# A change to a kernel

A Trainium2 kernel in Tile. Each change is traced through the code before it is run; then its result is given, and at the end why.

## The inputs

From the reference program:

~~~python
kernel_name = 'mk_adj_resnorm_d4_adj_64_5ca39a'
~~~

The reference program's inputs, by name, type and shape:

~~~text
x: float32 [8, 2048, 64]
adj: float32 [2048, 2048]
L0_gnn_embedding: float32 [2048, 16]
L0_gnn_weight: float32 [16, 3, 64, 64]
L0_gnn_bias: float32 [16, 64]
L1_gnn_H: float32 [2048, 64]
L1_gnn_W: float32 [64, 64]
L1_gnn_W_ind: float32 [64, 64]
L1_gnn_a_node: float32 [64]
L1_gnn_a_gn: float32 [64]
L1_gnn_a_ge: float32 [64]
L1_gnn_fcW: float32 [64, 128]
L1_gnn_fcb: float32 [128]
L1_gnn_av: float32 [128]
L2_gnn_weight_self: float32 [64, 64]
L2_gnn_weight_neighbor: float32 [64, 64]
L2_gnn_bias: float32 [64]
L3_gnn_W: float32 [64, 64]
~~~

## The kernel

This version passes the check below. Parts that the changes do not touch are left out, as marked.

~~~python
from contextlib import ExitStack, contextmanager
from functools import partial
import concourse.bass as bass
from concourse import mybir
import concourse.tile as tile
from concourse.masks import make_identity
from concourse._compat import with_exitstack
F32 = mybir.dt.float32
F32R = mybir.dt.float32r
AF = mybir.ActivationFunctionType
ALU = mybir.AluOpType
AX = mybir.AxisListType
PSUM = bass.MemoryType.PSUM
DRAM = bass.MemoryType.DRAM
B, N, C, E, D, K, J = 8, 2048, 64, 64, 16, 3, 128
P = 128
NT = N // P
NQ, QW = 4, 512
NP = B // 2
BC = B * C
# ... lines 21 to 26 left out
    def __init__(self, tiles, per=1):
        self.tiles, self.per = tiles, per
# ... lines 29 to 68 left out
):
# ... lines 70 to 83 left out
    cols_of = {
# ... lines 85 to 97 left out
    def layernorm(ln, r, dst, name, swap=False, mhalf=None):
# ... lines 99 to 104 left out
        sq = ln([P, BC], "sq", f"sq_{name}")
        nc.scalar.activation(sq, r, AF.Square, scale=C ** -0.5)
        var = ln([P, B], "var", f"var_{name}")
        nc.vector.tensor_reduce(var, b_view(sq), AX.X, ALU.add)
        rstd = ln([P, B], "rstd", f"rstd_{name}")
# ... lines 110 to 164 left out
    def program_order():
        traced = nc.cur_bb.bb.instructions
        before = traced[-1]
        yield
        start = next(k for k in reversed(range(len(traced))) if traced[k] is before) + 1
        last = ordered
# ... lines 171 to 198 left out
    def lists_flag(box, tot, pm, w, an, avc):
# ... lines 200 to 202 left out
        part = box[:, NT:2 * NT + E + 3]
# ... lines 204 to 216 left out
        sq = part[0:C, NT + E + 2:NT + E + 3]
# ... lines 218 to 223 left out
        nc.tensor.matmul(tot, ones, part, start=True, stop=True)
# ... lines 225 to 369 left out
    def first_product(own, pre, rawp, mskp, y_hi, y_lo, prepare, after, bias_in, midway, own_masks):
        x_hi, x_lo = buffer(own, 0, "x_hi"), buffer(own, 1, "x_lo")
        with tc.tile_pool(name="acc0", bufs=7, space=PSUM) as ps_acc, tc.tile_pool(
            name="sm0", bufs=1, space=PSUM
        ) as ps_s:
# ... lines 375 to 390 left out
            def node_bias(step):
                et, emb_sb, bn_all, rest = bias_in
                if step == 0:
                    tr = ps_acc.tile([P, 2, P], F32, tag="acc", name="tr_et")
# ... lines 395 to 404 left out
                    bp = ps_acc.tile([P, NT // 2, C], F32, tag="acc", name=f"bp_{half}")
# ... lines 406 to 451 left out
            with program_order():
                warm = [ps_acc.tile([P, P], F32, tag="acc", name=f"warm_{k}") for k in range(2)]
# ... lines 454 to 458 left out
                for n, (q, i, kk, h) in enumerate(pieces):
                    begin(n + 2)
                    if i + h == 0:
                        accs[q] = [
                            ps_acc.tile([P, BC], F32, tag="acc", name=f"y1p_{4 * q + jj}")
# ... lines 464 to 472 left out
                    for t in range(2):
                        mt = 4 * kk + 2 * h + t
# ... lines 475 to 486 left out
                    if (i, h) == (3, 1):
                        for jj in range(4):
                            j = 4 * q + jj
                            s = cols_of["s1"][:, j:j + 1]
                            nc.scalar.activation(r_(y_hi[:, j, :]), accs[q][jj], AF.Copy, scale=s)
                            nc.vector.scalar_tensor_tensor(
                                r_(y_lo[:, j, :]), accs[q][jj], s, y_hi[:, j, :],
                                op0=ALU.mult, op1=ALU.subtract,
                            )
                for _ in steps:
                    pass
                nc.vector.tensor_scalar(cols_of["s2"], cols_of["s1"], 2.0, None, op0=ALU.mult)
                tr = ps_acc.tile([P, NP, P], F32, tag="acc", name="try1_0")
                for pr in range(NP):
                    for part in (y_hi, y_lo):
                        nc.tensor.matmul(
                            tr[:, pr, :], r_(part[:, 0, pr * P:(pr + 1) * P]), r_(ident_r),
                            start=part is y_hi, stop=part is y_lo,
                        )
                y1T = own.tile([P, NP, P], F32, tag="b0_6", name="y1T_0")
                nc.scalar.copy(y1T, tr)
                acc = ps_acc.tile([P, BC], F32, tag="acc", name="y2p_0")
                for mt in range(NT):
                    for part in (y_hi, y_lo):
                        nc.tensor.matmul(
                            acc, r_(own_masks[mt // 8][:, mt % 8, :]), r_(part[:, mt, :]),
                            start=mt == 0 and part is y_hi, stop=mt == NT - 1 and part is y_lo,
                        )
                y2 = own.tile([P, BC], F32, tag="b0_10", name="y2_0")
                nc.scalar.activation(y2, acc, AF.Copy, scale=cols_of["s2"][:, 0:1])
        return {"y1": y1T, "y2n": y2}
    @with_exitstack
    def layer1(
        stack, own, wts, fcw_sb, fcb_sb, av_sb, fcg_sb, vecs, rden, hgr, aggp, agg_st, h_sb,
        i_hi, i_lo, mask_tile, times_mask, w2_sb, bias2_sb, ps_acc, early,
    ):
        l1 = stack.enter_context(tc.tile_pool(name="fl1", bufs=1))
        S = l1.tile([P, NT, P], F32, tag="S", name="S")
        NE = 4
        agg1, nagg = (
            l1.tile([P, BC], F32, tag=f"agg{i}", name=f"agg_{i}") for i in range(2)
        )
        minus1 = l1.tile([P, 1], F32, tag="minus1", name="minus1")
        nc.gpsimd.memset(minus1, -1.0)
        mhalf = l1.tile([P, B], F32, tag="mhalf", name="mhalf")
        nc.gpsimd.memset(mhalf, -0.5)
# ... lines 533 to 538 stand in the diff
                cols = slice(q * QW, (q + 1) * QW)
                nc.sync.dma_start(pT[:, cols], lists["pT"][q])
                nc.sync.dma_start(S[:, 4 * q:4 * q + 4, :], lists["S"][q])
            stage1 = ExitStack()
            ps_tr, ps_mm = (
                stage1.enter_context(tc.tile_pool(name=n, bufs=k, space=PSUM))
                for n, k in (("ftr", 1), ("fmm", 1))
            )
            with program_order():
# ... lines 548 to 551 left out
                low = slice(64, P)
                def parts(dst, full):
                    nc.vector.tensor_copy(r_(dst), full)
                    nc.vector.tensor_tensor(r_(dst[low]), full[low], dst[low], ALU.subtract)
# ... lines 556 to 569 stand in the diff
                    nc.tensor.matmul(fc[:, h, :], fcw_sb[rs], heT[rs], start=True, stop=True)
                th = fa.tile([P, 2, QW], F32, tag="the", name="the", bufs=1)
                nc.scalar.activation(th, fc, AF.Tanh, bias=fcg_sb)
                nc.vector.scalar_tensor_tensor(
                    b_view(he), b_view(agg), -1.0,
                    vecs[:, 2, :].unsqueeze(1).to_broadcast([P, B, C]), op0=ALU.add, op1=ALU.mult,
                )
                nc.vector.tensor_reduce(sums[:, 0, :], b_view(he), AX.X, ALU.add)
# ... lines 578 to 590 stand in the diff
                ese2 = fa.tile([P, 2, B], F32, tag="ese2", name="ese2", bufs=1)
                nc.vector.tensor_copy(r_(ese2[:, 0, :]), ese)
                nc.vector.tensor_tensor(r_(ese2[:, 1, :]), ese, ese2[:, 0, :], ALU.subtract)
# ... lines 594 to 600 left out
                def reciprocals(rec, low, lo, hi):
                    nc.vector.tensor_tensor(rec, rec, low, ALU.add)
                    nc.vector.tensor_scalar(rec, rec, TINY, None, op0=ALU.max)
                    nc.vector.reciprocal(hgr[:, lo:hi, 1, :], rec)
                dn = ps_tr.tile([P, NT, 2, B], F32, tag="tr", name="dnp")
                weight_sums(dn, 0, NE)
                nc.vector.tensor_copy(sums[:, 1, :], ese)
                parts(ext, sums)
                rec = fa.tile([P, NE, B], F32, tag="rec", name="rec", bufs=1)
                nc.scalar.copy(rec, dn[:, 0:NE, 0, :])
                reciprocals(rec, dn[:, 0:NE, 1, :], 0, NE)
                dn2 = ps_mm.tile([P, NT - NE, 2, B], F32, tag="mm", name="dnp2")
                weight_sums(dn2, NE, NT)
                nc.scalar.copy(late[0], dn2)
            stage1.close()
# ... lines 616 to 628 stand in the diff
            own.tile([P, BC], F32, tag=f"b1_{t}", name=f"x2_{t}") for t in range(NT)
        ])
        ps_g = stack.enter_context(tc.tile_pool(name="fg", bufs=1, space=PSUM))
        ps_m = stack.enter_context(tc.tile_pool(name="fm", bufs=2, space=PSUM))
        ps_s = stack.enter_context(tc.tile_pool(name="fs", bufs=1, space=PSUM))
        ps_fc = stack.enter_context(tc.tile_pool(name="ff", bufs=1, space=PSUM))
        extv = ext.rearrange("p k b -> p (k b)")
        def units(j, dst):
            ahead = j < 2
            t, gps, ds, ezs = {}, [None, None], [None, None], [None, None]
            def sx():
                oh = l1.tile([P, 4, P], F32, tag="oh", name=f"oh_{j}", bufs=4)
# ... lines 641 to 653 left out
            def copy_ST():
                t["ST"] = small("ST", f"ST_{j}", (P, P), 3)
                nc.scalar.copy(t["ST"], t["sm"][:, 0:P])
            def gates():
# ... lines 658 to 668 left out
            def tau():
                gate = t["gate"]
                nc.scalar.activation(gate, gate, AF.Tanh, scale=0.5)
                sig = small("sig", f"sig_{j}", (P, 4, B))
                nc.scalar.activation(sig, gate, AF.Copy, bias=0.5, scale=0.5)
                rest = small("rest", f"rest_{j}", (P, 4, B))
# ... lines 675 to 704 left out
            def lessen(i):
                n = 2 - i
                v = by_b(gps[i][:, 0:n])
                nc.vector.tensor_tensor(v, v, per_b(t["rest"], 2 * i, n), ALU.mult)
# ... lines 709 to 712 left out
            def dp():
                t["dp"] = ps_m.tile([P, BC], F32, tag="m", name=f"dp_{j}")
                nc.tensor.matmul(t["dp"], S[:, j, :], h_sb[:, j, :], start=True, stop=False)
                nc.tensor.matmul(t["dp"], r_(t["oh"][:, 3, :]), r_(nagg), start=False, stop=True)
            def t3():
                for b in range(B):
                    bc = slice(b * C, (b + 1) * C)
                    nc.scalar.activation(
                        ds[1][:, 1, bc], t["dp"][:, bc], AF.Copy, scale=t["sig"][:, 3, b:b + 1]
# ... lines 722 to 731 left out
            def add0():
                t["g"] = row("g", f"g_{j}")
# ... lines 734 to 737 left out
            def red():
                t["mv"] = ps_m.tile([P, BC], F32, tag="m", name=f"red_{j}")
                nc.tensor.matmul(t["mv"], t["ST"], ezs[1][:, 1], start=True, stop=True)
# ... lines 741 to 743 left out
            steps = dict(
                sx=sx, ST=copy_ST, gates=gates, tau=tau, dp=dp, t3=t3, a0=add0, ga=add1, red=red, g=g
            )
            for i in range(2):
                for name, f in (
                    ("ch", gated), ("gp", gather), ("m", lessen), ("z", mix), ("exp", exp),
                    ("e", elu), ("w", weight),
# ... lines 751 to 780 stand in the diff
            nc.gpsimd.tensor_tensor(r, g, xr, ALU.add)
            yield "xg"
            th = wts.tile([P, 2, BC], F32, tag="pm", name=f"th_{j}")
            fcs = []
            for i, src in enumerate((g, ind)):
# ... lines 786 to 793 left out
                if i == 1:
                    nc.scalar.activation(th, fcs[0], AF.Tanh, bias=fcg_sb)
                    yield "th0"
                fc = ps_fc.tile([P, 2, BC], F32, tag="fc", name=f"fc_{j}_{i}")
                for h in range(2):
                    rs = slice(h * 64, (h + 1) * 64)
                    nc.tensor.matmul(fc[:, h, :], fcw_sb[rs], sT[rs], start=True, stop=True)
                fcs.append(fc)
                yield f"fc{i}"
            nc.scalar.activation(fc, fc, AF.Tanh, bias=fcb_sb)
            yield "th1"
            nc.vector.tensor_tensor(th, fc, th, ALU.subtract)
            yield "sub"
            df = ps_s.tile([P, QW], F32, tag="sm", name=f"df_{j}")
            for half in range(2):
                for h in range(2):
                    k = 2 * half + h
                    nc.tensor.matmul(
                        df[32 * k:32 * k + 32, 0:2 * P], av32,
# ... lines 813 to 815 left out
            yield "df"
            rows = small("rows", f"rows_{j}", (P, 2 * P), 1)
            nc.scalar.activation(rows, df[:, 0:2 * P], AF.Tanh, scale=0.5)
            yield "rw"
            for l in range(2):
                transpose(df[:, (2 + l) * P:(3 + l) * P], rows[:, l * P:(l + 1) * P])
            yield "rt"
            sw = small("sw", f"sw_{j}")
            nc.scalar.copy(
                sw.rearrange("p (f l h) -> p l f h", l=2, h=2),
                df[:, 2 * P:4 * P]
                .rearrange("p (l f h e) -> p l f h e", l=2, f=2, h=2)[:, :, :, :, 0],
            )
            yield "sw"
            nc.vector.scalar_tensor_tensor(
                b_view(dlt), bcast(sw), 1.0, b_view(dlt), op0=ALU.add, op1=ALU.mult
            )
            yield "mult"
            nc.vector.scalar_tensor_tensor(r, dlt, 0.5, r, op0=ALU.mult, op1=ALU.add)
# ... lines 835 to 841 left out
            yield "centre"
            sq = row("sq", f"sq_{j}")
            nc.scalar.activation(sq, r, AF.Square, scale=C ** -0.5)
            yield "sq"
            var = small("var", f"var_{j}")
            nc.vector.tensor_reduce(var, b_view(sq), AX.X, ALU.add)
            yield "var"
            nc.gpsimd.tensor_scalar(var, var, EPS, None, op0=ALU.add)
            rstd = small("rstd", f"rstd_{j}")
            nc.gpsimd.tensor_tensor(rstd, var, mhalf, ALU.pow)
            yield "rstd"
            for b in range(B):
                bc = slice(b * C, (b + 1) * C)
                nc.scalar.activation(x2[:, j, bc], r[:, bc], AF.Copy, scale=rstd[:, b:b + 1])
            yield "x2"
        xT_of = {}
        def features2(j):
            tr = ps_m.tile([P, BC], F32, tag="m", name=f"tr2_{j}")
            for pr in range(NP):
                pc = slice(pr * P, (pr + 1) * P)
                transpose(tr[:, pc], x2[:, j, pc])
            xT_of[j] = small("sT", f"xT2_{j}", (P, BC))
            nc.scalar.copy(xT_of[j], tr)
        def layer2(j):
            xT = xT_of.pop(j)
            pool, tag = ((ps_g, "g"), (ps_fc, "fc"))[j % 2]
            mm = pool.tile([P, 2, BC], F32, tag=tag, name=f"u_{j}")
            mm = mm.rearrange("p h (r c) -> p h r c", r=NP)
            for pr in range(NP):
                for h in range(2):
                    rs = slice(h * 64, (h + 1) * 64)
                    nc.tensor.matmul(
# ... lines 874 to 877 left out
                return t[:, j, :].rearrange("p (r h c) -> p h r c", h=2, c=C)
            nc.scalar.copy(r_(by_half(i_hi)), mm[:, :, :, 0:C])
            nc.vector.tensor_tensor(by_half(x2), mm[:, :, :, C:2 * C], by_half(x2), ALU.add)
# ... lines 881 to 902 stand in the diff
                if 0 <= j < NT:
                    if who is unit:
                        who[j].pop(what)()
                        continue
                    got = next(who[j])
                    assert got == what, (j, got, what)
                    done.add((what, j))
# ... lines 910 to 949 stand in the diff
            m = own.tile([P, 4, P], F32, tag=f"b0_{home}", name=f"mp_{name}_{q}")
            nc.sync.dma_start(m, masks[j][:, 4 * q:4 * q + 4, :])
            parts.append(m)
        return Parts(parts)
    def layer0(
        own, l0s, rawp, mskp, ps_acc, ps_tr, ps_p, w_sb, emb_sb, bn_all, bad, deg, y_hi, y_lo,
        layer1s, load_weights, score_weights, late_weights, begun, l0, opening,
    ):
        h_sb, wb, vecs, av_sb, pm, es, hgr, aggp, rden, early = layer1s
        (raws, msk), terms, resid, norm, srow = begun, {}, {}, {}, {}
        x1s, xTs, hss, mds, scs, isplit, mms, tr15, dens = {}, {}, {}, {}, {}, {}, {}, [], {}
        homes = {"xT": (0, 1, 2), "xs": (3,), "ihi": (4,), "hs": (5,), "hsf": (15,), "y1T": (6, 7), "r": (8, 9),
                 "y2": (10,), "y2T": (11, 12), "cs": (13, 14)}
        turn = {"y1T": 0, "y2": 0}
        def tile(tag, name, shape=(P, BC), bufs=2):
            if tag in ("srow", "mhalf"):
                return l0.tile(list(shape), F32, tag=tag, name=name, bufs=bufs)
            if tag not in homes:
                return l0s.tile(list(shape), F32, tag=tag, name=name, bufs=bufs)
            turn[tag] = turn.get(tag, -1) + 1
            home = homes[tag][turn[tag] % len(homes[tag])]
            return own.tile(list(shape), F32, tag=f"b0_{home}", name=name)
        def load_adj(j):
            raws[j] = raws.get(j) or [load_half(rawp, j, h) for h in range(2)]
            srow[j] = tile("srow", f"srow_{j}", (P, P))
            nc.sync.dma_start(srow[j], s_row[0, j * P:(j + 1) * P].partition_broadcast(P))
        def load_x(j):
            xT = tile("xT", f"xT_{j}", (P, NP, P))
            nc.sync.dma_start(xT, xt[:, :, j * P:(j + 1) * P])
            terms[j] = {"x": xT, **({} if j else opening)}
# ... lines 980 to 1059 left out
        def product(j):
            acc = ps_acc.tile([P, BC], F32, tag="acc", name=f"y2p_{j}")
# ... lines 1062 to 1080 left out
        def counted(j, i):
            dp = ps_tr.tile([P, QW], F32, tag="tr", name=f"dgp_{j}")
# ... lines 1083 to 1114 left out
        def centred(j, step):
# ... lines 1116 to 1119 left out
            else:
# ... lines 1121 to 1123 left out
                sq = tile("y2", f"sq_l0_{j}")
                nc.scalar.activation(sq, r, AF.Square, scale=C ** -0.5)
                norm[j] = sq
        def normed(j, step):
            r = resid[j]
            if step == 1:
                var = tile("var", f"var_l0_{j}", (P, B), 1)
# ... lines 1131 to 1134 left out
            else:
                rstd = tile("rstd", f"rstd_l0_{j}", (P, B), 1)
# ... lines 1137 to 1150 left out
        def half_normed(bq, step):
# ... lines 1152 to 1155 left out
                    tile("rstd", f"rstd_l0_{j}", (P, B), 1), tile("y2", f"sq_l0_{j}")
                ]
                x1s[j] = tile("x1", f"x1_{j}", bufs=1)
            s, var, rstd, sq = norm[j]
# ... lines 1160 to 1176 left out
        def half_features(bq):
            j = NT - 1
            if bq == 0:
                xTs[j] = tile("xT1", f"xT1_{j}", (P, NP, P), 1)
                tr15.append(ps_p.tile([P, 2, 2, 4 * C], F32, tag="pp", name="trx_last"))
# ... lines 1182 to 1216 left out
        def copied(j, n, what):
            if what == "sc" and j not in scs:
                scs[j] = tile("sg", f"sg_{j}", (P, B, 2), 1)
            for h in range(2):
# ... lines 1221 to 1230 left out
                elif what == "hi":
                    nc.scalar.activation(
                        r_(half_of(parts_of(j)[0], n, h)), mm[:, :, C:2 * C], AF.Copy
                    )
                else:
                    hi, lo = (half_of(t, n, h) for t in parts_of(j))
                    nc.vector.tensor_tensor(r_(lo), mm[:, :, C:2 * C], hi, ALU.subtract)
        def project(j, n):
            projected(j, n)
            for what in ("hi", "h", "sc", "lo"):
                copied(j, n, what)
# ... lines 1242 to 1247 left out
        def half_weighted(n):
            j = NT - 1
            if n == 0:
                hss[j] = tile("hsf", f"hs_{j}")
            for h in range(2):
                weights = es[:, j].rearrange("p (r h) -> p h r", h=2)[:, h, 2 * n:2 * n + 2]
                nc.vector.scalar_tensor_tensor(
                    half_of(hss[j], n, h), mms[j, n][h][:, :, 0:C], 1.0,
                    weights.unsqueeze(2).to_broadcast([P, 2, C]), op0=ALU.add, op1=ALU.mult,
                )
        def half_gather(n):
            cols = slice(n * BC // 2, (n + 1) * BC // 2)
            nc.tensor.matmul(
                aggp[:, cols], mds[NT - 1], hss[NT - 1][:, cols], start=False, stop=n == 1
            )
        def weighted(j):
# ... lines 1264 to 1274 left out
            lo = tile("y1" if j == NT - 2 else "x1", f"hs_lo_{j}", bufs=1)
            nc.scalar.copy(r_(hi), hs)
            nc.gpsimd.tensor_tensor(r_(lo), hs, hi, ALU.subtract)
# ... lines 1278 to 1283 stand in the diff
        def spread():
            md = tile("md", f"md_{NT - 1}", (P, 2, E))
            nc.gpsimd.tensor_copy(md, pm[:, NT - 1, :].unsqueeze(1).to_broadcast([P, 2, E]))
            mds[NT - 1] = md.rearrange("p h e -> p (h e)")
        def industry_early():
            a = mask_parts(own, 0, (4, 6, 13, 14), "l1")
            acc = ps_acc.tile([P, BC], F32, tag="acc", name="ind_0")
            def steps():
                for mt in range(NT):
                    for part in (y_hi, y_lo):
                        nc.tensor.matmul(
                            acc, r_(a[:, mt, :]), r_(part[:, mt, :]),
                            start=mt == 0 and part is y_hi, stop=mt == NT - 1 and part is y_lo,
# ... lines 1297 to 1299 left out
            def go_on(n):
                for _ in range(n):
                    next(going, None)
# ... lines 1303 to 1318 left out
        def visit(j):
# ... lines 1320 to 1326 left out
            if j + 1 < NT:
                for _ in product(j + 1):
                    pass
# ... lines 1330 to 1334 left out
            if j == NT - 2:
                for t in range(len(kept_i)):
                    for y, kept_part in zip((y_hi, y_lo), kept_i[t]):
# ... lines 1338 to 1341 left out
            elif j > 2:
                nc.vector.tensor_tensor(rden, rden, dens[j - 2], ALU.add)
        def last_tile():
            last = NT - 1
            early[0](6)
            half_features(0)
            gather(last - 1)
            denp = ps_p.tile([P, 2, 2, 4 * C], F32, tag="pp", name="denp")[:, 0, 0, 0:B]
            nc.tensor.matmul(denp, mds[last - 1], es[:, last - 1, :], start=True, stop=False)
            projected(last, 0)
            half_normed(1, 0)
            half_normed(1, 1)
            copied(last, 0, "sc")
            weights_of(last, slice(0, 4))
            copied(last, 0, "h")
            copied(last, 0, "hi")
            half_normed(1, 2)
            half_weighted(0)
# ... lines 1360 to 1365 stand in the diff
            half_weighted(1)
            early[0](1)
            half_gather(0)
            nc.tensor.matmul(denp, mds[last], es[:, last, :], start=False, stop=True)
# ... lines 1370 to 1373 left out
            for what in ("h", "hi", "lo"):
                copied(last, 1, what)
        with program_order():
# ... lines 1377 to 1387 left out
            for j in range(NT):
                when(j + 2, load_adj)
                when(j + 2, load_x)
                for g in range(8):
                    weigh(j, g)
                    if g == 0:
                        if j == 0:
                            load_weights()
                        elif j == 2:
# ... lines 1397 to 1400 left out
                    elif g == 1:
# ... lines 1402 to 1406 left out
                    elif g == 2 and j == NT - 1:
                        normed(j - 1, 1)
                    elif g == 2 and j == 0:
# ... lines 1410 to 1445 left out
    def short_program(top):
# ... lines 1447 to 1485 left out
        big = top.enter_context(tc.tile_pool(name="big", bufs=1))
        y_hi = buffer(big, 0, "y_hi")
        y_lo = Tiles([
# ... lines 1489 to 1498 left out
        def mask_tile(pool, j, name):
            a = pool.tile([P, NT, P], F32, tag="mj", name=f"mj_{name}_{j}")
            nc.sync.dma_start(a, masks[j])
            return a
        def times_mask(acc, a, hi, lo, mt):
            for part in (hi, lo):
                nc.tensor.matmul(
                    acc, r_(a[:, mt, :]), r_(part[:, mt, :]),
                    start=mt == 0 and part is hi, stop=mt == NT - 1 and part is lo,
                )
        def ln_tiles(pool):
            return lambda shape, tag, name: pool.tile(shape, F32, tag=tag, name=name)
        own = top.enter_context(tc.tile_pool(name="own", bufs=1))
        agg_st, acc_st = ExitStack(), ExitStack()
        early = []
        with tc.tile_pool(name="l0", bufs=1) as l0, tc.tile_pool(
            name="raw", bufs=4
        ) as rawp, tc.tile_pool(name="msk", bufs=4) as mskp:
# ... lines 1517 to 1522 left out
            def ahead(h):
                begun[0][0].append(load_half(rawp, 0, h))
                own_masks.append(mask_half(mskp, begun[0][0][h], 0, h))
                begun[1][0, h] = own_masks[h]
            with tc.tile_pool(name="pre", bufs=1) as pre:
                opening = first_product(
                    own, pre, rawp, mskp, y_hi, y_lo, lambda ps: prepare(ps, pre), ahead, bias_in,
                    fetch, own_masks,
                )
            h_sb = buffer(own, 1, "h")
            ps_acc = acc_st.enter_context(tc.tile_pool(name="fi", bufs=1, space=PSUM))
            aggp = agg_st.enter_context(tc.tile_pool(name="fag", bufs=1, space=PSUM)).tile(
                [P, BC], F32, tag="agg", name="aggp"
            )
            with tc.tile_pool(name="l0s", bufs=2) as l0s, tc.tile_pool(
                name="trs0", bufs=2, space=PSUM) as ps_tr, tc.tile_pool(
                name="pps0", bufs=2, space=PSUM
            ) as ps_p:
                layer0(
                    own, l0s, rawp, mskp, ps_acc, ps_tr, ps_p, w_sb, emb_sb, bn_all, bad, deg,
                    y_hi, y_lo, (h_sb, wb, vecs, av_sb, pm, es, hgr, aggp, rden, early),
                    load_weights, score_weights, late_weights, begun, l0, opening,
                )
                s1, dinv = cols_of["s1"], cols_of["dinv"]
# ... lines 1547 to 1550 left out
                nc.vector.tensor_tensor(cols_of["dinv2"], dinv, dinv, ALU.mult)
                nc.vector.tensor_tensor(cols_of["sdinv"], s1, dinv, ALU.mult)
                nc.vector.tensor_scalar(deg, deg, 1.0, None, op0=ALU.max)
                nc.vector.reciprocal(deg, deg)
                nc.vector.tensor_tensor(cols_of["sdeg"], s1, deg, ALU.mult)
                nc.vector.tensor_reduce(bad[:, 0:1], bad, AX.X, ALU.add)
                sp = ps_tr.tile([P, QW], F32, tag="tr", name="badp")
                nc.tensor.matmul(sp[:, 0:1], ones, bad[:, 0:1], start=True, stop=True)
# ... lines 1559 to 1569 stand in the diff
            name="acc2", bufs=2, space=PSUM
        ) as ps_acc, tc.tile_pool(name="tr2", bufs=2, space=PSUM) as ps_tr, tc.tile_pool(
            name="mm2", bufs=2, space=PSUM
        ) as ps_mm:
# ... lines 1574 to 1581 left out
            v_hi = buffer(own, 0, "v_hi")
            v_lo01 = wts.tile([P, 2, BC], F32, tag="pm", name="v_lo01")
            v_lo = Tiles([v_lo01[:, t] for t in range(2)] + [
                ylop.tile([P, BC], F32, tag=f"b0_{t}", name=f"v_lo_{t}") for t in range(2, NT)
            ])
            def projected(j):
                xT = x_transposed(x2, j, f"l3_{j}")
# ... lines 1589 to 1593 left out
                di = cols_of["dinv"][:, j:j + 1]
                nc.scalar.activation(r_(v_hi[:, j, :]), mm, AF.Copy, scale=di)
                nc.vector.scalar_tensor_tensor(
                    r_(v_lo[:, j, :]), mm, di, v_hi[:, j, :], op0=ALU.mult, op1=ALU.subtract
                )
                nc.vector.scalar_tensor_tensor(
                    x2[:, j, :], mm, cols_of["dinv2"][:, j:j + 1], x2[:, j, :],
# ... lines 1601 to 1610 stand in the diff
                )
                layernorm(ln, r, x2[:, j, :], f"l2_{j}")
                if j:
                    projected(j - 1)
            projected(NT - 1)
            for j in range(NT):
                a = mask_tile(mjp, j, "l3")
                acc = ps_acc.tile([P, BC], F32, tag="acc", name=f"a3_{j}")
                for mt in range(NT):
                    times_mask(acc, a, v_hi, v_lo, mt)
                r = l2p.tile([P, BC], F32, tag="r", name=f"r3_{j}")
                nc.vector.scalar_tensor_tensor(
                    r, acc, cols_of["sdinv"][:, j:j + 1], x2[:, j, :], op0=ALU.mult, op1=ALU.add
                )
# ... lines 1625 to 1630 stand in the diff
        def ln(shape, tag, name):
            return lnp.tile(shape, F32, tag=tag, name=name)
        l02 = ExitStack()
# ... lines 1634 to 1643 left out
        def a_loader(pool):
            held = {}
            def piece(q, kk):
                if (q, kk) not in held:
                    if len(held) == AT_BUFS:
                        del held[next(iter(held))]
                    t = pool.tile([P, 4, QW], F32, tag="at", name=f"at_{q}_{kk}")
# ... lines 1651 to 1654 left out
        def a_times(piece, q, jj, rhs, acc):
            for mt in range(NT):
                nc.tensor.matmul(
                    acc,
                    piece(q, mt // 4)[:, mt % 4, jj * P:(jj + 1) * P],
                    rhs[:, mt, :],
                    start=mt == 0,
                    stop=mt == NT - 1,
                )
        with tc.tile_pool(name="gl0", bufs=1) as l0, tc.tile_pool(
            name="gat0", bufs=AT_BUFS
        ) as at0, tc.tile_pool(name="gacc0", bufs=2, space=PSUM) as ps_acc, tc.tile_pool(
            name="gtr0", bufs=2, space=PSUM
        ) as ps_tr, tc.tile_pool(name="gpp0", bufs=2, space=PSUM) as ps_p:
            piece = a_loader(at0)
            w_sb, emb_sb, fetch = load_w0(l0)
            for i in range(2 * K + 1):
# ... lines 1672 to 1685 left out
                    acc = ps_acc.tile([P, BC], F32, tag="acc", name=f"y1p_{j}")
# ... lines 1687 to 1707 left out
                    acc = ps_acc.tile([P, QW], F32, tag="acc", name=f"y2p_{q}_{pr}")
# ... lines 1709 to 1754 left out
        w1_sb = wts.tile([P, 2, P], F32, tag="w1", name="w1_sb")
# ... lines 1756 to 1791 left out
        with tc.tile_pool(name="g_h", bufs=1) as hp:
# ... lines 1793 to 1799 left out
            with tc.tile_pool(name="g_l1b", bufs=1) as l1b, tc.tile_pool(
                name="g_l1s", bufs=2
            ) as l1s, tc.tile_pool(name="g_trb", bufs=2, space=PSUM) as ps_tr, tc.tile_pool(
                name="g_mmb", bufs=4, space=PSUM
            ) as ps_mm, tc.tile_pool(name="g_aggb", bufs=1, space=PSUM) as ps_agg:
# ... lines 1805 to 1899 left out
            with tc.tile_pool(name="g_l1c", bufs=2) as l1c, tc.tile_pool(
                name="g_l1t", bufs=2
            ) as l1t, tc.tile_pool(name="g_l1z", bufs=2) as l1z, tc.tile_pool(
                name="g_trc", bufs=2, space=PSUM
            ) as ps_tr, tc.tile_pool(name="g_hb", bufs=2, space=PSUM) as ps_hb, tc.tile_pool(
                name="g_gp", bufs=1, space=PSUM
            ) as ps_g:
                def coefficients(pr):
                    l2 = l1c.tile([P, NT, 2, E], F32, tag="l2", name=f"l2_{pr}", bufs=1)
# ... lines 1909 to 1977 left out
                for i, (pr, half, f) in enumerate(steps):
                    if f == 0:
                        gp = ps_g.tile([P, HW], F32, tag="g", name=f"g_{pr}_{half}")
                    now, ready = ready, None
# ... lines 1982 to 1996 left out
        with tc.tile_pool(name="g_l1e", bufs=2) as l1e, tc.tile_pool(
            name="g_acce", bufs=2, space=PSUM
        ) as ps_acc, tc.tile_pool(name="g_fce", bufs=2, space=PSUM) as ps_fc, tc.tile_pool(
            name="g_dfe", bufs=2, space=PSUM
        ) as ps_df, tc.tile_pool(name="g_tre", bufs=2, space=PSUM) as ps_tr:
            for q in range(NQ):
                cols = slice(q * QW, (q + 1) * QW)
                dg = ps_df.tile([P, QW], F32, tag="df", name=f"dg_{q}")
# ... lines 2005 to 2009 left out
                for pr in range(NP):
                    acc = ps_acc.tile([P, QW], F32, tag="acc", name=f"ind_{q}_{pr}")
# ... lines 2012 to 2019 left out
                    ind = l1e.tile([P, QW], F32, tag="ind", name=f"indT_{q}_{pr}")
                    nc.vector.tensor_tensor(ind, acc, rdeg, ALU.mult)
                    g = gT[:, pr, cols]
                    df = ps_df.tile([P, QW], F32, tag="df", name=f"df_{q}_{pr}")
                    for n, (h, s) in enumerate((h, s) for h in range(2) for s in range(2)):
                        rs = slice(h * 64, (h + 1) * 64)
                        fc = ps_fc.tile([P, QW], F32, tag="fc", name=f"fc_{q}_{pr}_{n}")
# ... lines 2027 to 2035 left out
                for jj in range(4):
# ... lines 2037 to 2040 left out
                    xr = l1e.tile([P, BC], F32, tag="th", name=f"xr_{j}")
# ... lines 2042 to 2054 left out
        with tc.tile_pool(name="g_l2", bufs=1) as l2p, tc.tile_pool(
            name="g_acc2", bufs=2, space=PSUM
        ) as ps_acc, tc.tile_pool(name="g_tr2", bufs=2, space=PSUM) as ps_tr, tc.tile_pool(
# ... lines 2058 to 2088 left out
                    acc = ps_acc.tile([P, BC], F32, tag="acc", name=f"a2_{j}")
# ... lines 2090 to 2109 left out
                    acc = ps_acc.tile([P, BC], F32, tag="acc", name=f"a3_{j}")
# ... lines 2111 to 2120 left out
    needed = nc.values_load(
        flag[0:1, 0:1], min_val=0, max_val=1,
        skip_runtime_bounds_check_because="written as 0 or 1 above",
    )
# ... lines 2125 to 2127 left out
def kernel(**inputs):
# ... lines 2129 to 2159 left out
    for name, a in laid.items():
        arrays[f"in_{name}"] = np.ascontiguousarray(a)
        args.append(
            nc.dram_tensor(f"in_{name}", a.shape, mybir.dt.from_np(a.dtype), kind="ExternalInput").ap()
        )
    args.append(nc.dram_tensor("out_0", (N, BC), F32, kind="ExternalOutput").ap())
# ... lines 2166 to 2169 left out
~~~

## The check

Each version is built for the chip and then run in the instruction-level simulator with its race detector on. The run must end, and the outputs must be finite and agree with the reference within bounds. A version can fail by a data race, a semaphore race, a deadlock, NaN or inf, wrong values, a read of memory that it has not written, or a refusal by the build. The simulator fills memory that was never written with NaN and refuses most reads of bytes that still belong to an earlier tile. Tile gives a tile its slot at its first write; tiles of one tag take their slots in the order in which the code first writes them, while other ready work may be reordered; a deadlock over slots is found when the kernel is built.

## Change 1, to the kernel above

~~~diff
--- before.py
+++ after.py
@@ -533,6 +533,33 @@
         ext = l1.tile([P, 2, B], F32, tag="ext", name="ext")
         av32 = l1.tile([P, 32], F32, tag="av32", name="av32")
         nc.gpsimd.tensor_copy(av32, av_sb.to_broadcast([P, 32]))
+        turn = {}
+        homes = {"g": (0, 1, 2, 3), "dlt": (4, 5, 7), "ind": (14, 15), "r": (8, 9, 10),
+                 "xr": (6, 12), "sq": (13,)}
+        def row(tag, name):
+            turn[tag] = turn.get(tag, -1) + 1
+            home = homes[tag][turn[tag] % len(homes[tag])]
+            return own.tile([P, BC], F32, tag=f"b0_{home}", name=name)
+        def industry(j):
+            if j == 0:
+                acc = early[1]
+            else:
+                a = second if j == 1 else mask_tile(mjp, j, "l1")
+                acc = ps_acc.tile([P, BC], F32, tag="acc", name=f"ind_{j}")
+                for mt in range(NT):
+                    times_mask(acc, a, i_hi, i_lo, mt)
+                    if mt % 2 == 1 or j == 1:
+                        yield "i"
+            ind = row("ind", f"ind_{j}")
+            nc.scalar.activation(ind, acc, AF.Copy, scale=cols_of["sdeg"][:, j:j + 1])
+            ind_of[j] = ind
+            yield "ind"
+        g_of, ind_of, dlt_of = {}, {}, {}
+        product = {j: industry(j) for j in range(NT)}
+        second = mask_parts(own, 1, (7, 8, 9, 12), "l1b")
+        def ahead(n):
+            for _ in range(n):
+                assert next(product[1]) == "i"
         with tc.tile_pool(name="fa", bufs=2) as fa:
             pT = fa.tile([E, N], F32, tag="pT", name="pT", bufs=1)
             for q in range(NQ):
@@ -556,14 +583,15 @@
                 nc.vector.scalar_tensor_tensor(he, he, 1.0, agg, op0=ALU.min, op1=ALU.max)
                 sums = fa.tile([P, 2, B], F32, tag="sums", name="sums", bufs=1)
                 late = [own.tile([P, NT - NE, 2, B], F32, tag="b0_11", name="rest_sums")]
-                early[0](3)
+                early[0](NT)
+                assert next(product[0]) == "ind"
                 tr = ps_tr.tile([P, NP, P], F32, tag="tr", name="trhe")
                 for pr in range(NP):
                     transpose(tr[:, pr, :], he[:, pr * P:(pr + 1) * P])
                 heT = fa.tile([P, NP * P], F32, tag="hs", name="heT", bufs=3)
                 nc.scalar.copy(heT, tr.rearrange("p r c -> p (r c)"))
                 parts(agg1, agg)
-                early[0](1)
+                ahead(1)
                 fc = ps_mm.tile([P, 2, QW], F32, tag="mm", name="fche")
                 for h in range(2):
                     rs = slice(h * 64, (h + 1) * 64)
@@ -578,13 +606,14 @@
                 full = fa.tile([P, BC], F32, tag="full", name="full", bufs=1)
                 nc.vector.tensor_scalar(full, agg, -1.0, None, op0=ALU.mult)
                 parts(nagg, full)
-                early[0](1)
+                ahead(3)
                 sp = ps_tr.tile([P, QW], F32, tag="sm", name="sep")
                 for b in range(B):
                     nc.tensor.matmul(
                         sp[:, b:b + 1], th[:, b % 2, (b // 2) * P:(b // 2 + 1) * P], av_sb,
                         start=True, stop=True,
                     )
+                ahead(2)
                 ese = fa.tile([P, B], F32, tag="ese", name="ese", bufs=1)
                 nc.vector.tensor_scalar(ese, sp[:, 0:B], TOP, None, op0=ALU.min)
                 nc.scalar.activation(ese, ese, AF.Exp)
@@ -616,13 +645,6 @@
             agg_st.close()
         fw = stack.enter_context(tc.tile_pool(name="fw", bufs=2))
         mjp = stack.enter_context(tc.tile_pool(name="mj1", bufs=2))
-        turn = {}
-        homes = {"g": (0, 1, 2, 3), "dlt": (4, 5, 7), "ind": (14,), "r": (8, 9, 10),
-                 "xr": (6, 12), "sq": (13,)}
-        def row(tag, name):
-            turn[tag] = turn.get(tag, -1) + 1
-            home = homes[tag][turn[tag] % len(homes[tag])]
-            return own.tile([P, BC], F32, tag=f"b0_{home}", name=name)
         def small(tag, name, shape=(P, B), bufs=2):
             return fw.tile(list(shape), F32, tag=tag, name=name, bufs=bufs)
         x2 = Tiles([
@@ -751,30 +773,11 @@
                 ):
                     steps[f"{name}{i}"] = partial(f, i)
             return steps
-        def industry(j):
-            if j:
-                a = mask_tile(mjp, j, "l1")
-                acc = ps_acc.tile([P, BC], F32, tag="acc", name=f"ind_{j}")
-            else:
-                acc = early[1]
-            for mt in range(NT):
-                if j:
-                    times_mask(acc, a, i_hi, i_lo, mt)
-                if mt % 2 == 1:
-                    yield "i"
-            sdeg = cols_of["sdeg"][:, j:j + 1]
-            ind = row("ind", f"ind_{j}")
-            nc.scalar.activation(ind, acc, AF.Copy, scale=sdeg)
-            ind_of[j] = ind
-            yield "ind"
+        def mix_and_norm(j):
+            ind, g = ind_of[j], g_of[j]
             dlt = row("dlt", f"dlt_{j}")
-            nc.vector.scalar_tensor_tensor(
-                dlt, acc, sdeg, g_of[j], op0=ALU.mult, op1=ALU.subtract
-            )
-            dlt_of[j] = dlt
+            nc.vector.tensor_tensor(dlt, ind, g, ALU.subtract)
             yield "dlt"
-        def mix_and_norm(j):
-            ind, g, dlt = ind_of[j], g_of[j], dlt_of[j]
             xr = row("xr", f"xr_{j}")
             nc.sync.dma_start(xr, kept[j])
             r = row("r", f"r1_{j}")
@@ -881,22 +884,28 @@
             nc.vector.tensor_tensor(
                 r_(by_half(i_lo)), mm[:, :, :, 0:C], by_half(i_hi), ALU.subtract
             )
-        g_of, ind_of, dlt_of = {}, {}, {}
         unit = {j: units(j, g_of) for j in range(NT)}
         mixer = {j: mix_and_norm(j) for j in range(NT)}
-        product = {j: industry(j) for j in range(NT)}
         ramp = (
-            "0.sx 0.ST 0.gates 0.tau 0.ch0 0.gp0 0.gp1 0.dp 0.ind 0.ch1 0.m0 0.t3 1.sx 1.ST 0.m1 1.gates "
-            "1.tau 1.ch0 0.z0 0.exp0 0.z1 0.exp1 0.e0 0.w0 1.gp0 1.dp 0.e1 1.gp1 1.ch1 0.w1 "
-            "1.m0 1.z0 1.t3 1.exp0 0.a0 0.ga 1.m1 1.z1 1.exp1 0.red 2.sx 2.ST 1.e0 1.w0 2.gates 2.tau "
-            "2.ch0 0.g 1.e1 1.w1 1.a0"
+            "0.sx 0.ST 0.gates 0.tau rest 0.ch0 0.gp0 0.gp1 0.dp 0.m0 0.ch1 0.t3 1.sx 1.ST 1.gates 1.tau "
+            "1.ch0 1.i 1.i 1.i 1.i 0.z0 0.exp0 0.m1 0.z1 0.exp1 0.e0 0.w0 1.gp0 1.dp 1.i 0.e1 0.w1 "
+            "1.gp1 1.ch1 1.m0 1.z0 1.exp0 1.t3 0.a0 0.ga 1.i 0.red 1.m1 1.e0 1.w0 1.z1 1.exp1 1.i 2.sx "
+            "2.ST 2.gates 2.tau 2.ch0 1.i 1.i 1.i 0.g 1.e1 1.w1 1.a0"
         )
         turns = (
-            "q.ind u.gp0 o.rt o.sw u.m0 u.z0 q.dlt m.xg m.tr0 v.sx m.sT0 v.ST u.exp0 u.ch1 m.fc0 m.tr1 u.dp "
+            "q.ind u.gp0 o.rt o.sw u.m0 u.z0 m.dlt m.xg m.tr0 v.sx m.sT0 v.ST u.exp0 u.ch1 m.fc0 m.tr1 u.dp "
             "o.mult m.sT1 p.i m.th0 f.rstd u.t3 u.e0 p.i o.r m.fc1 v.gates u.w0 u.a0 o.s u.gp1 p.i "
             "v.tau p.i m.th1 u.m1 u.z1 s.ga p.i v.ch0 u.exp1 m.sub u.e1 o.centre s.red u.w1 f.x2 p.i "
             "m.df s.g o.sq m.rw o.var p.i p.i"
         )
+        ending = {
+            NT - 1: "q.ind o.rt o.sw m.dlt m.xg m.tr0 m.sT0 L m.fc0 m.tr1 o.mult m.sT1 s.ga s.red m.th0 m.fc1 "
+            "f.rstd o.r L m.th1 s.g o.s L o.centre m.sub f.x2 o.sq L m.df m.rw o.var L",
+            NT: "o.rt o.sw m.dlt m.xg m.tr0 m.sT0 L m.fc0 m.tr1 o.mult m.sT1 m.th0 m.fc1 f.rstd o.r L "
+            "m.th1 o.s L o.centre m.sub f.x2 o.sq L m.df m.rw o.var L",
+            NT + 1: "o.rt o.sw o.mult f.rstd o.r L o.s L o.centre f.x2 o.sq A A A o.var L A A A L",
+            NT + 2: "f.rstd f.x2 A A A A L L A A",
+        }
         done = set()
         def run(who, j, whats):
             for what in whats.split():
@@ -910,40 +919,49 @@
         def layer2_steps():
             features2(0)
             for j in range(NT):
-                while j + 1 < NT and ("x2", j + 1) not in done:
-                    yield
+                assert j + 1 == NT or ("x2", j + 1) in done
                 if j + 1 < NT:
                     features2(j + 1)
                 layer2(j)
                 yield
         last = layer2_steps()
+        def opening():
+            acc = ps_acc.tile([P, BC], F32, tag="acc", name="a2_0")
+            for mt in range(NT):
+                times_mask(acc, a_first, i_hi, i_lo, mt)
+                yield acc
         with program_order():
             for turn_ in ramp.split():
+                if turn_ == "rest":
+                    reciprocals(late[0][:, :, 0, :], late[0][:, :, 1, :], NE, NT)
+                    continue
                 j, what = turn_.split(".")
-                if what == "ind":
-                    early[0](NT)
-                    continue
-                run(unit, int(j), what)
-            run(product, 0, "i " * (NT // 2))
-            reciprocals(late[0][:, :, 0, :], late[0][:, :, 1, :], NE, NT)
+                run(product if what == "i" else unit, int(j), what)
             for t in range(1, NT + 3):
-                now = {"p": (product, t), "q": (product, t - 1), "u": (unit, t + 1), "v": (unit, t + 2),
+                now = {"p": (product, t + 1), "q": (product, t), "u": (unit, t + 1), "v": (unit, t + 2),
                        "s": (unit, t), "m": (mixer, t - 1), "o": (mixer, t - 2),
                        "f": (mixer, t - 3)}
-                for turn_ in turns.split():
-                    who, what = turn_.split(".")
-                    run(*now[who], what)
-                    if t > NT and 0 <= now[who][1] < NT:
-                        next(last, None)
-            a_first = mask_parts(own, 0, (11, 15, 0, 1), "l2")
+                if t == NT:
+                    a_first = mask_parts(own, 0, (11, 0, 1, 2), "l2")
+                    first = opening()
+                for turn_ in ending.get(t, turns).split():
+                    if turn_ == "L":
+                        next(last)
+                    elif turn_ == "A":
+                        acc = next(first)
+                    else:
+                        who, what = turn_.split(".")
+                        run(*now[who], what)
             for _ in last:
+                pass
+            for acc in first:
                 pass
             for j in range(NT):
                 nc.gpsimd.tensor_tensor(
                     b_view(x2[:, j, :]), b_view(x2[:, j, :]),
                     bias2_sb.unsqueeze(1).to_broadcast([P, B, C]), ALU.add,
                 )
-        return x2, a_first
+        return x2, acc
     def mask_parts(own, j, homes, name):
         parts = []
         for q, home in enumerate(homes):
@@ -1278,6 +1296,8 @@
             hss[j] = hi, lo
         def gather(j):
             for part in hss[j]:
+                if j == NT - 2 and part is hss[j][1]:
+                    early[0](2)
                 nc.tensor.matmul(
                     aggp, r_(mds[j]), r_(part), start=j == 0 and part is hss[0][0], stop=False
                 )
@@ -1360,6 +1380,7 @@
             copied(last, 0, "lo")
             early[0](3)
             half_features(1)
+            early[0](1)
             projected(last, 1)
             copied(last, 1, "sc")
             weights_of(last, slice(4, 8))
@@ -1559,11 +1580,10 @@
                 nc.vector.tensor_scalar(bad[:, 0:1], sp[:, 0:1], 0.5, None, op0=ALU.is_lt)
                 nc.vector.tensor_tensor(bad[:, 0:1], bad[:, 0:1], fine, ALU.mult)
                 nc.vector.tensor_scalar(flag, bad[:, 0:1], -1.0, 1.0, op0=ALU.mult, op1=ALU.add)
-        x2, a_first = layer1(
+        x2, a2_first = layer1(
             own, wts, fcw_sb, fcb_sb, av_sb, fcg_sb, vecs, rden, hgr, aggp, agg_st, h_sb, y_hi,
             y_lo, mask_tile, times_mask, w2_sb, bias2_sb, ps_acc, early,
         )
-        acc_st.close()
         with tc.tile_pool(name="mj2", bufs=3) as mjp, tc.tile_pool(
             name="l2", bufs=2
         ) as l2p, tc.tile_pool(name="ylo", bufs=1) as ylop, tc.tile_pool(
@@ -1601,10 +1621,12 @@
                     op0=ALU.mult, op1=ALU.add,
                 )
             for j in range(NT):
-                a = mask_tile(mjp, j, "l2") if j else a_first
-                acc = ps_acc.tile([P, BC], F32, tag="acc", name=f"a2_{j}")
-                for mt in range(NT):
-                    times_mask(acc, a, y_hi, y_lo, mt)
+                acc = a2_first
+                if j:
+                    a = mask_tile(mjp, j, "l2")
+                    acc = ps_acc.tile([P, BC], F32, tag="acc", name=f"a2_{j}")
+                    for mt in range(NT):
+                        times_mask(acc, a, y_hi, y_lo, mt)
                 r = l2p.tile([P, BC], F32, tag="r", name=f"r2_{j}")
                 nc.vector.scalar_tensor_tensor(
                     r, acc, cols_of["s1"][:, j:j + 1], x2[:, j, :], op0=ALU.mult, op1=ALU.add
@@ -1625,6 +1647,7 @@
                 o = l2p.tile([P, BC], F32, tag="o", name=f"o_{j}")
                 layernorm(ln, r, o, f"l3_{j}")
                 nc.scalar.dma_start(out[j * P:(j + 1) * P, :], o)
+        acc_st.close()
     def general_program(ctx):
         gen = ctx.enter_context(tc.tile_pool(name="gen", bufs=1))
         lnp = ctx.enter_context(tc.tile_pool(name="ln", bufs=2))
~~~

### Trace

1. The hunks in order.
 - Layer1 head: `homes`, `row` and `industry` move up; `ind` gets homes (14, 15); `second` loads mask 1 into own tags b0_7, 8, 9, 12; `ahead` is added.
 - Stage1: `early[0](NT)` and `product[0]`'s "ind" come first, then `ahead` 1, 3, 2 on `product[1]`.
 - `industry` no longer makes dlt; `mix_and_norm` computes dlt from `ind` and `g`.
 - New `ramp`, `turns` and `ending` strings; `p` and `q` run one tile earlier.
 - `layer2_steps` asserts instead of yielding; "L" steps start at t = 15.
 - `opening` runs the a2_0 product in the fi bank; layer1 returns `acc`.
 - layer0: `early[0](2)` inside gather(14), `early[0](1)` in `last_tile`.
 - `acc_st.close()` moves to after the layer 2 and 3 pools.

2. Do the step counts match the asserts? `industry(1)` yields "i" 16 times. `ahead` takes 1+3+2 = 6. The ramp takes 4, 1, 1, 1 and 3, which is 10, so the total is 16 and `q.ind` at t = 1 gets "ind". Other j yield 8; `turns` holds eight `p.i`. Tile 15 gets its eight at t = 14 and its "ind" at t = 15. These agree.

3. Mixer sequences in `ending`. At t = 15, m (tile 14) runs dlt, xg, tr0, sT0, fc0, tr1, sT1, th0, fc1, th1, sub, df, rw, the same order as in `turns`. o runs rt, sw, mult, r, s, centre, sq, var. f runs rstd, x2. The strings at 16, 17 and 18 drop only tiles past 15. Every name matches.

4. L counts: t = 15 has 5, t = 16 has 5, t = 17 has 4, t = 18 has 2, which is 16. The L with index k needs x2 of tile k+1. k = 13 needs x2[14], done by `f.x2` at t = 17. k = 14 needs x2[15], done at t = 18 before the L. No assert fires.

5. Could layer2 overwrite `i_hi` before the industry products finish? Product 15's matmuls are issued at t = 14 and `layer2(0)` comes at t = 15; Tile tracks that WAR. `opening` reads mt 0 to 5 at t = 17 after at least 12 layer2 calls, mt 6 to 9 at t = 18 after 14, and the rest after 16. The values are the new ones.

6. The single `acc` bank: ind_0 is read by the activation in `assert next(product[0]) == "ind"`, before `ahead(1)` writes ind_1. Each later `q.ind` precedes the next `p.i`. a2_0 starts at t = 17, after ind_15 was read at t = 15. After layer1 the banks are 1 (fi) + 2 + 2 + 2 = 7 of 8.

7. Own homes. ind_j is written at t = j and read at t = j+1 by `m.dlt` and the transpose; ind_{j+2} reuses the home at t = j+2. `second` occupies b0_7, 8, 9 and 12 until product 1 ends inside the ramp; r1_0 (home 8) comes at t = 1, r1_1 (9) and xr_1 (12) at t = 2, dlt_2 (7) at t = 3. `a_first` takes 11, 0, 1, 2 at t = 16, when of the g tiles only g_15 (home 3) is live and rest_sums has been consumed by "rest". No conflict appears.

8. New early counts: the printed calls in `last_tile` and gather(14) give 6+2+3+1+1 = 13. The yield granularity and lines 1370 to 1373 are left out. With a yield per mt, row 15, whose second half is written last, is not reached by the printed calls.

9. PSUM slots during an L. `layer2(j)` takes `((ps_g, "g"), (ps_fc, "fc"))[j % 2]`. `ps_fc` is `name="ff", bufs=1`, and the mixer puts `fc_{j}_{i}` under the same tag "fc". Does an odd L fall while a mixer fc tile is live? Previously `next(last)` ran only for t > 16, when m had no tile left. Now L shares turns with m.

10. t = 15 by hand. L index 0 stands after `m.sT0`: layer2(0) uses "g". Then `m.fc0`, `m.th0`, `m.fc1` leave fc_14_1 in the only fc slot. The string continues `m.fc1 f.rstd o.r L m.th1`. That L has index 1: features2(2), then layer2(1), whose u_1 asks for tag "fc". fc_14_1 still has `nc.scalar.activation(fc, fc, AF.Tanh, bias=fcb_sb)` (th1) and `nc.vector.tensor_tensor(th, fc, th, ALU.subtract)` (sub) ahead of it.

11. Can those readers run first? u_1's first matmul waits for the release of fc_14_1, so for sub, so for th1 on ScalarE. layer2(1) also issues `nc.scalar.copy(r_(by_half(i_hi)), mm[:, :, :, 0:C])`, which reads u_1 and stands before th1. Under `with program_order():` the ScalarE copy precedes th1. The Trainium skill's PSUM page states that the ScalarE and VectorE queues are strict FIFO. The chain closes: u_1 matmul → sub → th1 → copy of u_1 → u_1 matmul. The VectorE add on u_1 also stands before sub, a second closed chain.

12. Might a second slot open it? "g" and "fc" tiles are [P, 2, 512] fp32, 2 banks each. fg 2 + fm 2 + fs 1 + ff 2 + fi 1 = 8, and bufs is 1. There is no spare slot. The body of `program_order` is largely left out; its name and its use around per-engine step lists indicate that engine order is kept. If it left ScalarE and VectorE free, th1 and sub could be hoisted.

13. Other odd Ls. t = 15 index 3 follows `m.sub`: free. t = 16 index 5 precedes `m.fc0`: free. Index 7 stands at `m.th1 o.s L o.centre m.sub`: layer2(7) asks for "fc" before sub of tile 15, and its VectorE ops precede that sub. That is a second cycle of the same kind. Index 9 and those at t = 17 and 18 meet no live mixer fc tile.

14. Weighing: counts, asserts, SBUF homes, the acc bank and data order hold. The one fault is the circular wait on the single "fc" slot, first at t = 15 with u_1 against fc_14_1. It follows on every schedule that keeps the program order and would be met while building, before any value is computed. The forecast is a deadlock; the remaining doubt is the unseen body of `program_order`.

Verdict before the run: it deadlocks (chance of passing: 17 in 100).

### Result

The version deadlocked.

~~~text
DeadlockException: Deadlock detected!
Tile u_1_8889 (needed by I-8890, InstMatmult from kernel.py::876) is waiting for a slot of tag 'fc' of pool 'ff' (bufs=1); all of that tag's slots are held by fc_14_1_8875.
If the tiles on a line above must be live at the same time, raise bufs= for their tag or give some of them another tag.
  line 2189, in kernel: with tile.TileContext(nc) as tc:
~~~

## Trying a fix

Steps 10 and 11 found it: u_1 (I-8890, InstMatmult) waits for tag 'fc' of pool 'ff', bufs=1, held by fc_14_1, whose `m.th1` and `m.sub` come after that L. Step 13's L 7 before tile 15's `m.sub` repeats it; both need a free 'fc' slot.

~~~diff
--- before.py
+++ after.py
@@ -900,8 +900,8 @@
         )
         ending = {
-            NT - 1: "q.ind o.rt o.sw m.dlt m.xg m.tr0 m.sT0 L m.fc0 m.tr1 o.mult m.sT1 s.ga s.red m.th0 m.fc1 "
-            "f.rstd o.r L m.th1 s.g o.s L o.centre m.sub f.x2 o.sq L m.df m.rw o.var L",
+            NT - 1: "q.ind o.rt o.sw m.dlt m.xg m.tr0 m.sT0 L m.fc0 m.tr1 o.mult m.sT1 s.ga s.red m.th0 L m.fc1 "
+            "f.rstd o.r m.th1 s.g o.s L o.centre m.sub f.x2 o.sq L m.df m.rw o.var L",
             NT: "o.rt o.sw m.dlt m.xg m.tr0 m.sT0 L m.fc0 m.tr1 o.mult m.sT1 m.th0 m.fc1 f.rstd o.r L "
-            "m.th1 o.s L o.centre m.sub f.x2 o.sq L m.df m.rw o.var L",
+            "m.th1 o.s o.centre m.sub L f.x2 o.sq L m.df m.rw o.var L",
             NT + 1: "o.rt o.sw o.mult f.rstd o.r L o.s L o.centre f.x2 o.sq A A A o.var L A A A L",
             NT + 2: "f.rstd f.x2 A A A A L L A A",
~~~

L 1 now runs after `m.th0` frees fc_14_0 and before `m.fc1`; L 7 runs after `m.sub` frees fc_15_1. Even Ls use tag "g". The counts stay 5 and 5, and every needed x2 is ready. L 1 adds tr2_2 while `red` holds one of two "m" slots, and xT2_2 while the mixer's copy is likely in "sT"; layer2(1) frees xT2_1 first. A fault hidden behind the deadlock, such as the early counts, is the main doubt. Chance of passing: 77 in 100.

The patched version passed the check.

The check confirms that the deadlock is gone and that values, counts and slots hold with both moves. The patch cures the fault: each odd L now stands where the one "fc" slot is free, with 5 and 5 Ls kept. It gives up only two positions, and `m.fc1` now waits for u_1's readers. The move of L 7 was not tested alone, so its need is not proven; the patched version was not run on a chip.

## Why change 1 failed

A tag's single slot has to be released before its next tile's first write, so no reader of the old tile may be ordered behind work that waits for the new one. The rule comes from the message and the code. Before the change, `t > NT` guarded `next(last)`, and by then the mixer had no tile left at its "fc" steps.

On a chip. The build stops while the instructions are being ordered, so no program exists and nothing reaches a chip.

The trace in hindsight. The forecast was right. Steps 10 and 11 decided it. Step 2's `Other j yield 8` is wrong for j = 0, since `industry(0)` takes `early[1]` and yields only "ind"; the counts it goes on to compare still agree. Step 12 leaned on the left-out body of `program_order`, and the result settles that doubt for this pair. Step 8's yield granularity rests on left-out lines and stays unseen, but the pass shows that the early counts, which the patch left alone, give right values. Step 13's second cycle was never met by itself: the build stopped at the first, and the patched version moves that L behind `m.sub`.

To carry over. When generator steps are re-interleaved under a fixed program order, list for each tag every user that shares its slots, and check that no reader of a tile that holds a slot is ordered behind work that waits for that slot. Placing the last reader before the next tile's first write, as the patch does, is one way. Where the pool is chosen by parity, walk each odd and even step in the schedule string.
